# Layer 1 row sums of x1 moved from VectorE's residual step to copies with accumulator output on ScalarE, with the semaphore counts adjusted

A Trainium2 kernel in raw Bass, reviewed for correctness before it was run.

## The reference

~~~python
import numpy as np
import jax
import jax.numpy as jnp
def _softmax(x, axis=-1):
    return jax.nn.softmax(x, axis=axis)
def _gelu(x):
    return jax.nn.gelu(x, approximate=True)
def _silu(x):
    return jax.nn.silu(x)
def _sigmoid(x):
    return jax.nn.sigmoid(x)
def _layernorm(x, axis=-1, eps=1e-05):
    m = jnp.mean(x, axis=axis, keepdims=True)
    v = jnp.var(x, axis=axis, keepdims=True)
    return (x - m) / jnp.sqrt(v + eps)
def _scatter_add(tgt, idx, src, axis=0):
    return tgt.at[idx].add(src)
def _segment_sum(src, seg, n):
    return jax.ops.segment_sum(src, seg, n)
kernel_name = 'mk_conv_seq_d2_conv_nhwc128_r4_410a8e'
def setup_inputs(seed: int=0):
    np.random.seed(seed)
    _w = jnp.asarray
    def _rec_inputs():
        import jax
        import jax.numpy as jnp
        _gk = jax.random.key(seed)
        x = -0.000125 + 0.9999 * jax.random.normal(jax.random.fold_in(_gk, 1), (1, 128, 128, 32), jnp.float32)
        return x
    x = _rec_inputs()
    def _L0_conv_setup():
        import jax, jax.numpy as jnp
        import numpy as np
        EPS = 1e-05
        def _layernorm(x, w, b):
            m = jnp.mean(x, axis=-1, keepdims=True)
            v = jnp.mean(jnp.square(x - m), axis=-1, keepdims=True)
            return (x - m) * jax.lax.rsqrt(v + EPS) * w + b
        key = jax.random.key(seed)
        ks = jax.random.split(key, 8)
        N, S, Z, E = (1, 128, 32, 32)
        scale = 0.02
        return {'pair_repr': jax.random.normal(ks[0], (N, S, S, Z), dtype=jnp.float32), 'ln1_w': jnp.ones((Z,), jnp.float32), 'ln1_b': jnp.zeros((Z,), jnp.float32), 'left1': jax.random.normal(ks[1], (Z, E), jnp.float32) * scale, 'left2': jax.random.normal(ks[2], (Z, E), jnp.float32) * scale, 'right1': jax.random.normal(ks[3], (Z, E), jnp.float32) * scale, 'right2': jax.random.normal(ks[4], (Z, E), jnp.float32) * scale, 'ln2_w': jnp.ones((E,), jnp.float32), 'ln2_b': jnp.zeros((E,), jnp.float32), 'out_w': jax.random.normal(ks[5], (E, Z), jnp.float32) * scale, 'gate': jax.random.normal(ks[6], (Z, Z), jnp.float32) * scale}
    _L0_conv_all = _L0_conv_setup()
    _L0_conv_in = {k: v for k, v in _L0_conv_all.items() if k in ('ln1_w', 'ln1_b', 'left1', 'left2', 'right1', 'right2', 'ln2_w', 'ln2_b', 'out_w', 'gate')}
    del _L0_conv_all
    def _L1_conv_setup():
        import jax, jax.numpy as jnp
        import numpy as np
        LN_EPS = 1e-05
        def _layer_norm(x, scale, bias):
            mu = jnp.mean(x, axis=-1, keepdims=True)
            var = jnp.mean(jnp.square(x - mu), axis=-1, keepdims=True)
            return (x - mu) * jax.lax.rsqrt(var + LN_EPS) * scale + bias
        key = jax.random.key(seed)
        ks = jax.random.split(key, 8)
        B, N, C, H = (1, 96, 32, 32)
        s_in = 1.0 / np.sqrt(C)
        s_h = 1.0 / np.sqrt(H)
        return {'pair': jax.random.normal(ks[0], (B, N, N, C), jnp.float32), 'W_left': jax.random.normal(ks[1], (C, H), jnp.float32) * s_in, 'b_left': jnp.zeros((H,), jnp.float32), 'W_right': jax.random.normal(ks[2], (C, H), jnp.float32) * s_in, 'b_right': jnp.zeros((H,), jnp.float32), 'W_gate': jax.random.normal(ks[3], (C, H), jnp.float32) * s_in, 'b_gate': jnp.zeros((H,), jnp.float32), 'W_eq': jax.random.normal(ks[4], (C, H), jnp.float32) * s_in, 'b_eq': jnp.zeros((H,), jnp.float32), 'W_out': jax.random.normal(ks[5], (H, C), jnp.float32) * s_h, 'b_out': jnp.zeros((C,), jnp.float32), 'ln_scale': jnp.ones((C,), jnp.float32), 'ln_bias': jnp.zeros((C,), jnp.float32)}
    _L1_conv_all = _L1_conv_setup()
    _L1_conv_in = {k: v for k, v in _L1_conv_all.items() if k in ('W_left', 'b_left', 'W_right', 'b_right', 'W_gate', 'b_gate', 'W_eq', 'b_eq', 'W_out', 'b_out', 'ln_scale', 'ln_bias')}
    del _L1_conv_all
    return {'x': x, 'L0_conv_ln1_w': _L0_conv_in['ln1_w'], 'L0_conv_ln1_b': _L0_conv_in['ln1_b'], 'L0_conv_left1': _L0_conv_in['left1'], 'L0_conv_left2': _L0_conv_in['left2'], 'L0_conv_right1': _L0_conv_in['right1'], 'L0_conv_right2': _L0_conv_in['right2'], 'L0_conv_ln2_w': _L0_conv_in['ln2_w'], 'L0_conv_ln2_b': _L0_conv_in['ln2_b'], 'L0_conv_out_w': _L0_conv_in['out_w'], 'L0_conv_gate': _L0_conv_in['gate'], 'L1_conv_W_left': _L1_conv_in['W_left'], 'L1_conv_b_left': _L1_conv_in['b_left'], 'L1_conv_W_right': _L1_conv_in['W_right'], 'L1_conv_b_right': _L1_conv_in['b_right'], 'L1_conv_W_gate': _L1_conv_in['W_gate'], 'L1_conv_b_gate': _L1_conv_in['b_gate'], 'L1_conv_W_eq': _L1_conv_in['W_eq'], 'L1_conv_b_eq': _L1_conv_in['b_eq'], 'L1_conv_W_out': _L1_conv_in['W_out'], 'L1_conv_b_out': _L1_conv_in['b_out'], 'L1_conv_ln_scale': _L1_conv_in['ln_scale'], 'L1_conv_ln_bias': _L1_conv_in['ln_bias']}
def reference(x, L0_conv_ln1_w, L0_conv_ln1_b, L0_conv_left1, L0_conv_left2, L0_conv_right1, L0_conv_right2, L0_conv_ln2_w, L0_conv_ln2_b, L0_conv_out_w, L0_conv_gate, L1_conv_W_left, L1_conv_b_left, L1_conv_W_right, L1_conv_b_right, L1_conv_W_gate, L1_conv_b_gate, L1_conv_W_eq, L1_conv_b_eq, L1_conv_W_out, L1_conv_b_out, L1_conv_ln_scale, L1_conv_ln_bias):
    import jax
    import jax.numpy as jnp
    def _L0_conv_ref(pair_repr, ln1_w, ln1_b, left1, left2, right1, right2, ln2_w, ln2_b, out_w, gate):
        import jax, jax.numpy as jnp
        import numpy as np
        EPS = 1e-05
        def _layernorm(x, w, b):
            m = jnp.mean(x, axis=-1, keepdims=True)
            v = jnp.mean(jnp.square(x - m), axis=-1, keepdims=True)
            return (x - m) * jax.lax.rsqrt(v + EPS) * w + b
        residual = pair_repr
        x = _layernorm(pair_repr, ln1_w, ln1_b)
        left = jax.nn.sigmoid(x @ left1) * (x @ left2)
        right = jax.nn.sigmoid(x @ right1) * (x @ right2)
        p = jnp.einsum('nsre,nkre->nske', left, right)
        p = _layernorm(p, ln2_w, ln2_b)
        g = jax.nn.sigmoid(jnp.einsum('nsrz,zy->nsry', x, gate))
        q = jnp.einsum('nrse,ez->nsrz', p, out_w) * g
        return residual + q
    def _L1_conv_ref(pair, W_left, b_left, W_right, b_right, W_gate, b_gate, W_eq, b_eq, W_out, b_out, ln_scale, ln_bias):
        import jax, jax.numpy as jnp
        import numpy as np
        LN_EPS = 1e-05
        def _layer_norm(x, scale, bias):
            mu = jnp.mean(x, axis=-1, keepdims=True)
            var = jnp.mean(jnp.square(x - mu), axis=-1, keepdims=True)
            return (x - mu) * jax.lax.rsqrt(var + LN_EPS) * scale + bias
        left = pair @ W_left + b_left
        right = pair @ W_right + b_right
        gate = jax.nn.sigmoid(pair @ W_gate + b_gate)
        left = left + (pair @ W_eq + b_eq)
        right_sum = jnp.sum(right, axis=2, keepdims=True)
        out = left * right_sum
        out = out * gate
        out = out @ W_out + b_out
        return _layer_norm(out + pair, ln_scale, ln_bias)
    def _gn(v, G=32, eps=1e-05):
        B_, H_, W_, C_ = v.shape
        g = v.reshape(B_, H_, W_, G, C_ // G)
        m = jnp.mean(g, axis=(1, 2, 4), keepdims=True)
        s = jnp.var(g, axis=(1, 2, 4), keepdims=True)
        return ((g - m) / jnp.sqrt(s + eps)).reshape(v.shape)
    def _ln_c(v, eps=1e-06):
        m = jnp.mean(v, axis=-1, keepdims=True)
        s = jnp.var(v, axis=-1, keepdims=True)
        return (v - m) / jnp.sqrt(s + eps)
    def _ln_t(v, eps=1e-05):
        m = jnp.mean(v, axis=-1, keepdims=True)
        s = jnp.var(v, axis=-1, keepdims=True)
        return (v - m) / jnp.sqrt(s + eps)
    def _to_tokens(v):
        B_, H_, W_, C_ = v.shape
        return v.reshape(B_, H_ * W_, C_)
    def _from_tokens(t, like):
        return t.reshape(like.shape)
    x = _L0_conv_ref(x, L0_conv_ln1_w, L0_conv_ln1_b, L0_conv_left1, L0_conv_left2, L0_conv_right1, L0_conv_right2, L0_conv_ln2_w, L0_conv_ln2_b, L0_conv_out_w, L0_conv_gate)
    x = _L1_conv_ref(x, L1_conv_W_left, L1_conv_b_left, L1_conv_W_right, L1_conv_b_right, L1_conv_W_gate, L1_conv_b_gate, L1_conv_W_eq, L1_conv_b_eq, L1_conv_W_out, L1_conv_b_out, L1_conv_ln_scale, L1_conv_ln_bias)
    return x
_drawn_inputs = setup_inputs
def setup_inputs(seed=0):
    import zlib
    import numpy as np
    out = dict(_drawn_inputs(seed))
    spreads = {'L0_conv_ln1_w': (1.0, 0.57),
     'L0_conv_ln1_b': (0.0, 0.1),
     'L0_conv_ln2_w': (1.0, 0.6),
     'L0_conv_ln2_b': (0.0, 0.1),
     'L1_conv_b_left': (0.0, 0.1),
     'L1_conv_b_right': (0.0, 0.1),
     'L1_conv_b_gate': (0.0, 0.27),
     'L1_conv_b_eq': (0.0, 0.1),
     'L1_conv_b_out': (0.0, 0.8),
     'L1_conv_ln_scale': (1.0, 0.2),
     'L1_conv_ln_bias': (0.0, 0.1)}
    factors = {'L0_conv_left1': 5.885, 'L0_conv_right1': 8.0, 'L0_conv_gate': 8.0}
    for name, (base, spread) in spreads.items():
        noise = np.random.default_rng([zlib.crc32(name.encode()), seed]).standard_normal(out[name].shape)
        drawn = base * np.exp(spread * noise) if base else spread * noise
        out[name] = jnp.asarray(drawn.astype(out[name].dtype))
    for name, factor in factors.items():
        out[name] = (out[name] * factor).astype(out[name].dtype)
    return out
~~~

## The kernel before

This version passed the check below.

Parts that the change does not touch are left out, as marked.

~~~python
import concourse.bass as bass
from concourse import mybir
from contextlib import ExitStack
P = 128
CH = 32
GRP = P // CH
CHUNKS = 8
SPC = P // CHUNKS
COLS = SPC * CH
BLK = COLS // P
EPS = 1e-5
MATS = ["left1", "right1", "left2", "right2", "gate0", "out0", "wleft", "weq", "wgate", "wright", "wout"]
VECS = ["ln1_w", "ln1_b", "ln2_w", "ln2_b", "b_left", "b_eq", "b_right", "b_gate", "b_out"]
ROWS = ["ln_scale", "ln_bias"]
SUMS1 = [(0, 8), (8, 16)] + [(16 * n, 16 * n + 16) for n in range(1, 8)]
ROOTS1 = [(0, 8), (8, 16), (16, 32), (32, 48), (48, 64), (64, 96), (96, 128)]
TURNS = [(0, 8), (8, 16)] + [(16 * n, 16 * n + 16) for n in range(1, 8)]
OWN_CENTRE = 1
WARM_UP = 10
ROOTS2 = [(0, 2), (2, 4), (4, 6), (6, 8)]
GATE0_BANK = [3, 4, 6, 7, 3, 5, 6, 7]
RAW = (2, 3, 4)
ROOTS3 = [(0, 1), (1, 3), (3, 5), (5, 6), (6, 7), (7, 8)]
ROOT3_AT = {4: 0, 6: 1, 8: 2, 9: 3}
SCALE_AT = {5: [0], 7: [1], 8: [2]}
BIAS_AT = {6: [0], 8: [1]}
OWN_BIAS = 6
# ... lines 28 to 38 left out
def pair_layers(nc, x, weights, rows, out):
    fp32, fp32r = mybir.dt.float32, mybir.dt.float32r
    ALU, ACT, AX = mybir.AluOpType, mybir.ActivationFunctionType, mybir.AxisListType
# ... lines 42 to 44 left out
    with ExitStack() as ctx:
        def sb(name, shape, dt=fp32):
            return ctx.enter_context(nc.sbuf_tensor(name, shape, dt))
        def sem(name):
            return ctx.enter_context(nc.semaphore(name))
# ... lines 50 to 60 left out
        q_bias = sb("q_bias", [P, 1])
        leq = sb("leq", [P, CH])
        leq_blk = sb("leq_blk", [P, P])
        centre_scaled = sb("centre_scaled", [P, P])
        wout_scaled = sb("wout_scaled", [P, P])
        leq_bias = sb("leq_bias", [P, 1])
        gate1_bias = sb("gate1_bias", [P, 1])
        gate1_blk = sb("gate1_blk", [P, P])
        right_blk = sb("right_blk", [P, P])
        right_bias = sb("right_bias", [P, 1])
        wout_mean = sb("wout_mean", [P, 1])
        wout_c = sb("wout_c", [P, CH])
        wout_blk = sb("wout_blk", [P, P])
        x_tok = sb("x_tok", [P, P, CH])
        xc = sb("xc", [P, P, CH])
        sq = sb("sq", [P, P, CH])
        xnT = sb("xnT", [P, CHUNKS, COLS])
        sig_lr = sb("sig_lr", [P, 3, COLS])
        lr = sb("lr", [P, 2 * CH, P])
        p_sb = sb("p_sb", [P, CH, P])
        stats2 = sb("stats2", [P, P, 3])
        gT = sb("gT", [P, CHUNKS, COLS])
        st = sb("st", [P, 3, P])
        stats1 = sb("stats1", [P, P, 3])
        std = sb("std", [P, 3, P])
        rstd = sb("rstd", [P, 3, P])
        eps = sb("eps", [P, 1])
        scratch = sb("scratch", [P, 1])
        t_tok = sb("t_tok", [P, 2, SPC, CH])
        tT = sb("tT", [P, 2, COLS])
        u = sb("u", [P, 2, COLS])
        x1T = sb("x1T", [P, 3, COLS])
        x1_sum = sb("x1_sum", [P, CHUNKS, BLK])
        rsum = sb("rsum", [P, CHUNKS, BLK])
        sig1 = sb("sig1", [P, 2, COLS])
        o_a = sb("o_a", [P, 2, COLS])
        oT = sb("oT", [P, 2, COLS])
        y = lr[:, 0:CH, :].rearrange("p f s -> p (f s)").rearrange("p (s c) -> p s c", c=CH)
        yn = lr[:, CH:2 * CH, :].rearrange("p f s -> p (f s)").rearrange("p (s c) -> p s c", c=CH)
        bank = ctx.enter_context(nc.psum_tensor("bank", [P, 8, COLS], fp32))
        def vec(name):
            i = len(MATS) * CH + VECS.index(name)
            return w_rep[:, i:i + 1]
        def mat(name):
            i = MATS.index(name) * CH
            return w_rep[:, i:i + CH]
        x_in = [sem(f"x_in{b}") for b in range(len(SUMS1))]
        w_in, r_in, x_out = sem("w_in"), sem("r_in"), sem("x_out")
        zeroed, consts, blocks, centre_ready = sem("zeroed"), sem("consts"), sem("blocks"), sem("centre_ready")
        out0_scaled_ready, out0_ready = sem("out0_scaled_ready"), sem("out0_ready")
        wout_centred = sem("wout_centred")
        stats1_ready, centred1_pool = sem("stats1_ready"), sem("centred1_pool")
        root1, rstd1 = sem("root1"), sem("rstd1")
        xn_ready, xn_pool = sem("xn_ready"), sem("xn_pool")
        lr_blk_ready, centre0 = sem("lr_blk_ready"), sem("centre0")
        step, eps_set, warm = sem("step"), sem("eps_set"), sem("warm")
        bo_ps, biases = sem("bo_ps"), sem("biases")
        xnT_ps, xnT_ready = sem("xnT_ps"), sem("xnT_ready")
        lr_ps, lr_sig, lr_ready = sem("lr_ps"), sem("lr_sig"), sem("lr_ready")
        tri_ps, p_ready = sem("tri_ps"), sem("p_ready")
        stats2_ready, root2, rstd2 = sem("stats2_ready"), sem("root2"), sem("rstd2")
        pool_step = sem("pool_step")
        g_ps, g_raw, g_ready = sem("g_ps"), sem("g_raw"), sem("g_ready")
        t0_ready, t_ready, tT_ps, tT_ready = sem("t0_ready"), sem("t_ready"), sem("tT_ps"), sem("tT_ready")
        q_ps, xT_ps, x1_ready = sem("q_ps"), sem("xT_ps"), sem("x1_ready")
        rs_ps, rs_ready, lg_ps, sig1_ready = (
            sem("rs_ps"), sem("rs_ready"), sem("lg_ps"), sem("sig1_ready"))
        oa_ready, oT_ready = sem("oa_ready"), sem("oT_ready")
        y_ps, y_ready, ysq_ready = sem("y_ps"), sem("y_ready"), sem("ysq_ready")
        var3, root3, rstd3 = sem("var3"), sem("root3"), sem("rstd3")
        out_scaled, ys_ps = sem("out_scaled"), sem("ys_ps")
        last_half, half_out = sem("last_half"), sem("half_out")
        scaled, final, final_vector = sem("scaled"), sem("final"), sem("final_vector")
        TT, Q, XT, LG, RS, Y = 0, 1, 2, 3, 5, 6
        SCALED = Q
        def halves(cols, lo, hi):
            v = cols.rearrange("p (n h k) -> p n (h k)", n=2, h=2)
            if hi - lo == SPC:
                return v
            h = lo % SPC // (SPC // 2)
            return v[:, :, h * P:(h + 1) * P]
        def even_first(features):
            return features.rearrange("p e (q n) -> p n q e", n=2)
        def stat(row, lo, hi):
            return place(row.rearrange("p (s a) -> p s a", a=1), lo, hi)
        def mean_of(lo, hi):
            v = place(stats1[:, :, 1:2], lo, hi)
            return v.to_broadcast([P, v.shape[1], v.shape[2], CH])
        def each_feature(row, lo, hi):
            v = stat(row, lo, hi)
            return v.to_broadcast([P, v.shape[1], v.shape[2], CH])
        def of_half(a):
            return bank[:, LG:LG + 2, a * COLS // 2:(a + 1) * COLS // 2]
        def in_order_turned(bank_, k):
            t, h = divmod(k, 2)
            return bank_.rearrange("p (h t g n c) -> p h t n g c", h=2, t=2, g=2, n=2)[:, h, t]
        def in_order(bank_, j):
            n, h = divmod(j, 2)
# ... lines 159 to 161 left out
        def _(sp):
# ... lines 163 to 168 left out
            for c in range(CHUNKS - 1):
                s = slice(c * SPC, (c + 1) * SPC)
                if c == OWN_BIAS:
                    sp.wait_ge(final_vector, 1)
                else:
                    sp.wait_ge(final, c + 1)
                sp.dma_start(out_tok_dram[:, s, :], sq[:, s, :]).then_inc(x_out, 16)
            s = slice(P - SPC // 2, P)
            sp.wait_ge(last_half, 2)
            sp.dma_start(out_tok_dram[:, s, :], sq[:, s, :]).then_inc(x_out, 16)
            sp.wait_ge(x_out, 16 * CHUNKS)
        @block.gpsimd
        def _(pool):
# ... lines 182 to 227 left out
            for n in (7, 8):
                normalise1(n)
            nc.gpsimd.tensor_scalar(out0_scaled[:], mat("out0"), vec("ln2_w"), None, ALU.mult
                                    ).then_inc(out0_scaled_ready, 1)
            block_diagonal(out0_raw_blk[:], mat("out0"))
            block_diagonal(gate0_blk[:], mat("gate0"))
            nc.gpsimd.tensor_tensor(leq[:], mat("wleft"), mat("weq"), ALU.add).then_inc(pool_step, 1)
            nc.gpsimd.tensor_tensor(leq_bias[:], vec("b_left"), vec("b_eq"), ALU.add).then_inc(pool_step, 1)
            pool.wait_ge(pool_step, 2)
            block_diagonal(leq_blk[:], leq[:])
# ... lines 238 to 249 left out
            def normalise2(c):
                s = slice(c * SPC, (c + 1) * SPC)
                pool.wait_ge(rstd2, holding(ROOTS2, c) + 1)
                if c >= 2:
# ... lines 254 to 257 left out
            def times_right(c):
                pool.wait_ge(oa_ready, c + 1)
                pool.wait_ge(rs_ready, c // 2 + 1)
                if c >= 2:
                    pool.wait_ge(y_ps, c - 1)
                nc.gpsimd.tensor_tensor(oT[:, c % 2].rearrange("p (b k) -> p b k", b=BLK),
                                        o_a[:, c % 2].rearrange("p (b k) -> p b k", b=BLK),
                                        rsum[:, c:c + 1, :].rearrange("p a b -> p b a").to_broadcast([P, BLK, P]),
                                        ALU.mult).then_inc(oT_ready, 1)
            def bias3(c):
                s = slice(c * SPC, (c + 1) * SPC)
                pool.wait_ge(scaled, c + 1)
                nc.gpsimd.tensor_tensor(sq[:, s, :], yn[:, s, :], row_rep[:, 1:2, :].to_broadcast([P, SPC, CH]),
                                        ALU.add).then_inc(final, 1)
            normalise2(1)
            for i in range(CHUNKS + 2):
# ... lines 274 to 287 left out
        def _(act):
            lo, hi = SUMS1[0]
            act.dma_start(place(x_tok[:], lo, hi)[:, 1], x_tok_dram[:, lo + 1:hi:2, :]).then_inc(x_in[0], 16)
            act.dma_start(w_rep[:], weights.rearrange("(a p) n -> a p n", a=1).to_broadcast([GRP, CH, n_w])
                          ).then_inc(w_in, 16)
            act.dma_start(row_rep[:], rows.rearrange("(a v) c -> a v c", a=1).to_broadcast([P, len(ROWS), CH])
                          ).then_inc(r_in, 16)
            def root(layer, lo, hi, done):
# ... lines 296 to 301 left out
            def root1_of(b):
                lo, hi = ROOTS1[b]
                act.wait_ge(stats1_ready, holding(SUMS1, hi - 1) + 1)
                root(0, lo, hi, root1)
            def affine1(n):
                lo, hi = TURNS[n]
                c = lo // SPC
                act.wait_ge(xnT_ps, n + 1)
                nc.scalar.activation(halves(xnT[:, c], lo, hi), halves(bank[:, n % 2], lo, hi), ACT.Identity,
                                     bias=vec("ln1_b"), scale=vec("ln1_w")).then_inc(xnT_ready, 1)
            def sigmoid_lr(c, h):
                j = 2 * c + h
                act.wait_ge(lr_ps, j + 1)
                if j >= 3:
                    act.wait_ge(lr_ready, j - 2)
                lo = 2 + 2 * (j % 3)
                src = bank[:, lo:lo + 2].rearrange("p b (s f) -> p (b s) f", f=4 * CH)
                nc.scalar.activation(sig_lr[:, j % 3].rearrange("p (s f) -> p s f", f=2 * CH),
                                     src[:, :, 0:2 * CH], ACT.Sigmoid).then_inc(lr_sig, 1)
            act.wait_ge(eps_set, 1)
            nc.scalar.activation(std[:, 0, 0:1], eps[:], ACT.Sqrt).then_inc(warm, 1)
            act.wait_ge(warm, 1)
            root1_of(0)
            root1_of(1)
            act.wait_ge(w_in, 16)
            affine1(0)
            root1_of(2)
# ... lines 329 to 341 left out
            for c in range(3, CHUNKS):
                if c < CHUNKS - 1:
                    affine1(c + 2)
                sigmoid_lr(c, 0)
                sigmoid_lr(c, 1)
            for b in range(8):
                act.wait_ge(tri_ps, b + 1)
                src = bank[:, b].rearrange("p (e s) -> p e s", e=4)
                nc.scalar.activation(p_sb[:, 4 * b:4 * b + 4, :], src, ACT.Copy).then_inc(p_ready, 1)
            def raw_gate0(c):
                act.wait_ge(g_ps, c + 1)
                nc.scalar.activation(gT[:, c], bank[:, GATE0_BANK[c]], ACT.Copy).then_inc(g_raw, 1)
            def gate0(c):
                if c in RAW:
                    act.wait_ge(g_raw, RAW.index(c) + 1)
                    nc.scalar.activation(gT[:, c], gT[:, c], ACT.Sigmoid).then_inc(g_ready, 1)
                else:
                    act.wait_ge(g_ps, c + 1)
                    nc.scalar.activation(gT[:, c], bank[:, GATE0_BANK[c]], ACT.Sigmoid).then_inc(g_ready, 1)
            def root2_of(b):
                first, last = ROOTS2[b]
                act.wait_ge(stats2_ready, last)
                root(1, first * SPC, last * SPC, root2)
            gate0(0)
            gate0(1)
            root2_of(0)
            for c in RAW:
                raw_gate0(c)
            def evacuate_tT(c):
                act.wait_ge(tT_ps, c + 1)
                if c >= 2:
                    act.wait_ge(q_ps, c - 1)
                nc.scalar.activation(tT[:, c % 2], bank[:, TT], ACT.Copy).then_inc(tT_ready, 1)
            def gate1(c):
                act.wait_ge(lg_ps, c + 1)
                if c >= 2:
                    act.wait_ge(oa_ready, c - 1)
                nc.scalar.activation(sig1[:, c % 2].rearrange("p (t k) -> p t k", t=2), of_half(1), ACT.Sigmoid,
                                     bias=gate1_bias[:]).then_inc(sig1_ready, 1)
            def evacuate_y(c):
                s = slice(c * SPC, (c + 1) * SPC)
                src = bank[:, Y + c % 2].rearrange("p (s c) -> p s c", c=CH)
                act.wait_ge(y_ps, c + 1)
                nc.scalar.activation(sq[:, s, :], src, ACT.Square).then_inc(ysq_ready, 1)
            def root3_of(b):
                act.wait_ge(var3, ROOTS3[b][1])
                root(2, ROOTS3[b][0] * SPC, ROOTS3[b][1] * SPC, root3)
            for i in range(CHUNKS + 3):
                if i == 1:
                    root2_of(1)
                if i < CHUNKS and i != 2:
                    evacuate_tT(i)
                if i == 1:
                    root2_of(2)
                    evacuate_tT(2)
                if i == 2:
                    gate0(2)
                    gate0(3)
                    act.wait_ge(biases, 3)
                if 0 <= i - 2 < CHUNKS - 1:
                    gate1(i - 2)
                if i == 2:
                    for c in range(4, CHUNKS):
                        gate0(c)
                if i == 4:
                    root2_of(3)
                if i in ROOT3_AT:
                    root3_of(ROOT3_AT[i])
                if i == CHUNKS:
                    nc.scalar.activation(scratch[:], eps[:], ACT.Sigmoid)
                    gate1(CHUNKS - 1)
                if 0 <= i - 3 < CHUNKS:
                    evacuate_y(i - 3)
                if i in ROOT3_AT and i < CHUNKS:
                    nc.scalar.activation(scratch[:], eps[:], ACT.Sigmoid)
            for b in range(len(ROOT3_AT), len(ROOTS3)):
                root3_of(b)
            s = slice(P - SPC, P - SPC // 2)
            act.wait_ge(last_half, 1)
            act.dma_start(out_tok_dram[:, s, :], sq[:, s, :]).then_inc(half_out, 16)
            act.wait_ge(half_out, 16)
        @block.vector
        def _(dve):
            steps = [0]
            def link(instruction):
                steps[0] += 1
                instruction.then_inc(step, 1)
                dve.wait_ge(step, steps[0])
            def statistics1(b):
                lo, hi = SUMS1[b]
                dve.wait_ge(x_in[b], arrived(b))
                c, half = lo // SPC * SPC, hi - lo < SPC
                first = lo % SPC // (SPC // 2) * GRP
                places = [c + 8 * n + first + k for n in range(2) for k in (0, 2)] if half else range(lo, hi, 2)
                for k in places:
# ... lines 437 to 443 left out
            def multiply_lr(c, h):
                j = 2 * c + h
                s = slice(c * SPC + h * SPC // 2, c * SPC + (h + 1) * SPC // 2)
                lo = 2 + 2 * (j % 3)
                src = bank[:, lo:lo + 2].rearrange("p b (s f) -> p (b s) f", f=4 * CH)
# ... lines 449 to 454 left out
            nc.vector.scalar_tensor_tensor(out=centre_blk[:], in0=mask[:].rearrange("p g c -> p (g c)"),
                                           scalar=-1.0 / CH, in1=ident[:], op0=ALU.mult,
                                           op1=ALU.add).then_inc(centre_ready, 1)
            statistics1(0)
            lo, hi = SUMS1[0]
# ... lines 460 to 494 left out
            nc.vector.tensor_tensor(leq_bias[:], leq_bias[:], bank[:, 1, CH + 1:CH + 2], ALU.subtract).then_inc(biases, 1)
            nc.vector.tensor_tensor(gate1_bias[:], vec("b_gate"), bank[:, 1, CH + 2:CH + 3], ALU.subtract).then_inc(biases, 1)
            link(nc.vector.tensor_tensor(right_bias[:], vec("b_right"), bank[:, 1, CH + 3:CH + 4], ALU.subtract))
            nc.vector.tensor_scalar(right_bias[:], right_bias[:], float(P), None, ALU.mult).then_inc(biases, 1)
            dve.wait_ge(w_in, 16)
            link(nc.vector.tensor_reduce(wout_mean[:], mat("wout"), AX.X, ALU.add))
            link(nc.vector.tensor_scalar(wout_mean[:], wout_mean[:], 1.0 / CH, None, ALU.mult))
            nc.vector.tensor_scalar(wout_c[:], mat("wout"), wout_mean[:], None, ALU.subtract
# ... lines 503 to 505 left out
                    dve.wait_ge(p_ready, 8)
                for k in range(c * SPC, (c + 1) * SPC, 2):
                    last = nc.vector.bn_stats(stats2[:, k:k + 2, :].rearrange("p s v -> p (s v)"), p_sb[:, :, k:k + 2])
                last.then_inc(stats2_ready, 1)
            def inverse2(b):
                s = slice(ROOTS2[b][0] * SPC, ROOTS2[b][1] * SPC)
                dve.wait_ge(root2, b + 1)
                nc.vector.reciprocal(rstd[:, 1, s], std[:, 1, s]).then_inc(rstd2, 1)
            statistics2(0)
            statistics2(1)
            statistics2(2)
            inverse2(0)
            dve.wait_ge(rstd2, 1)
            nc.vector.tensor_tensor(place(t_tok[:, 0], 0, SPC), even_first(p_sb[:, :, 0:SPC]),
                                    even_first(rstd[:, 1:2, 0:SPC]).to_broadcast([P, 2, SPC // 2, CH]),
                                    ALU.mult).then_inc(t0_ready, 1)
            statistics2(3)
            statistics2(4)
            inverse2(1)
            def sums_of_right(m):
                dve.wait_ge(rs_ps, m + 1)
                nc.vector.tensor_scalar(rsum[:, 2 * m:2 * m + 2].rearrange("p c b -> p (c b)"),
                                        bank[:, RS, 0:2 * BLK], right_bias[:], None, ALU.add).then_inc(rs_ready, 1)
            def residual0(c):
                dve.wait_ge(q_ps, c + 1)
                dve.wait_ge(g_ready, c + 1)
                link(nc.vector.scalar_tensor_tensor(out=u[:, c % 2], in0=bank[:, Q], scalar=q_bias[:], in1=gT[:, c],
                                                    op0=ALU.add, op1=ALU.mult))
                if c >= 2 and c % 2 == 0:
                    sums_of_right((c - 2) // 2)
                dve.wait_ge(xT_ps, c + 1)
                if c >= 3:
                    dve.wait_ge(y_ps, c - 2)
                for j in range(BLK):
                    b = slice(j * P, (j + 1) * P)
                    nc.vector.scalar_tensor_tensor(out=x1T[:, c % 3, b], in0=bank[:, XT, b], scalar=vec("b_out"),
                                                   in1=u[:, c % 2, b], op0=ALU.add, op1=ALU.add,
                                                   accum_out=x1_sum[:, c, j:j + 1]).then_inc(x1_ready, 1)
            def gated1(c):
                dve.wait_ge(lg_ps, c + 1)
                dve.wait_ge(sig1_ready, c + 1)
                if c >= 2:
                    dve.wait_ge(oT_ready, c - 1)
                nc.vector.scalar_tensor_tensor(out=o_a[:, c % 2].rearrange("p (t k) -> p t k", t=2), in0=of_half(0),
                                               scalar=leq_bias[:],
                                               in1=sig1[:, c % 2].rearrange("p (t k) -> p t k", t=2),
                                               op0=ALU.add, op1=ALU.mult).then_inc(oa_ready, 1)
            def variance3(c):
                s = slice(c * SPC, (c + 1) * SPC)
                dve.wait_ge(ysq_ready, c + 1)
                nc.vector.tensor_reduce(st[:, 2, s], sq[:, s, :], AX.X, ALU.add).then_inc(var3, 1)
            def inverse3(b):
                lo, hi = ROOTS3[b][0] * SPC, ROOTS3[b][1] * SPC
                dve.wait_ge(root3, b + 1)
                nc.vector.reciprocal(rstd[:, 2, lo:hi], std[:, 2, lo:hi]).then_inc(rstd3, 1)
            def weigh3(c):
                s = slice(c * SPC, (c + 1) * SPC)
                dve.wait_ge(ysq_ready, c + 1)
                src = bank[:, Y + c % 2].rearrange("p (s c) -> p s c", c=CH)
                nc.vector.tensor_tensor(y[:, s, :], src, row_rep[:, 0:1, :].to_broadcast([P, SPC, CH]),
                                        ALU.mult).then_inc(y_ready, 1)
            def scale3(c):
                s = slice(c * SPC, (c + 1) * SPC)
                dve.wait_ge(rstd3, holding(ROOTS3, c) + 1)
                dve.wait_ge(y_ready, c + 1)
                nc.vector.tensor_tensor(yn[:, s, :], y[:, s, :],
                                        rstd[:, 2:3, s].rearrange("p a s -> p s a").to_broadcast([P, SPC, CH]),
                                        ALU.mult).then_inc(scaled, 1)
            def normalise3(c, lo, hi):
                dve.wait_ge(ys_ps, c - CHUNKS + 3)
                src = bank[:, SCALED + c % 2].rearrange("p (s c) -> p s c", c=CH)[:, lo - c * SPC:hi - c * SPC, :]
# ... lines 577 to 613 left out
            inverse3(5)
            s = slice(OWN_BIAS * SPC, (OWN_BIAS + 1) * SPC)
            dve.wait_ge(scaled, OWN_BIAS + 1)
            nc.vector.tensor_tensor(sq[:, s, :], yn[:, s, :], row_rep[:, 1:2, :].to_broadcast([P, SPC, CH]),
                                    ALU.add).then_inc(final_vector, 1)
            lo = (CHUNKS - 1) * SPC
            dve.wait_ge(rstd3, len(ROOTS3))
            for h in (lo, lo + SPC // 2):
                normalise3(7, h, h + SPC // 2)
            for n, h in enumerate((lo, lo + SPC // 2)):
                dve.wait_ge(scaled, CHUNKS + n)
                nc.vector.tensor_tensor(sq[:, h:h + SPC // 2, :], yn[:, h:h + SPC // 2, :],
                                        row_rep[:, 1:2, :].to_broadcast([P, SPC // 2, CH]), ALU.add
                                        ).then_inc(last_half, 1)
        @block.tensor
        def _(pe):
            def transpose_xn(n):
# ... lines 631 to 637 left out
                c = lo // SPC
                for j in range(BLK) if hi - lo == SPC else range(lo % SPC // (SPC // 2), BLK, 2):
                    s = c * SPC + j * GRP
                    last = nc.tensor.transpose(bank[:, n % 2, j * P:(j + 1) * P],
                                               xc[:, s:s + GRP, :].rearrange("p s c -> p (s c)"), ident[:])
                last.then_inc(xnT_ps, 1)
            def project_lr(c, h):
# ... lines 645 to 648 left out
                for n in range(2):
                    k = 2 * n + h
                    for t in range(2):
                        half = slice(t * P // 2, (t + 1) * P // 2)
                        dst = bank[:, 2 + 2 * (j % 3) + t].rearrange("p (g n f) -> p n g f", g=2, n=2)[:, n]
                        last = nc.tensor.matmul(dst, xnT[half, c, k * P:(k + 1) * P],
# ... lines 655 to 682 left out
                if c < CHUNKS - 1:
                    transpose_xn(c + 2)
                project_lr(c, 0)
                project_lr(c, 1)
            pe.wait_ge(out0_scaled_ready, 1)
            pe.wait_ge(blocks, 5)
            pe.wait_ge(xnT_ready, len(TURNS))
            nc.tensor.matmul(bank[:, 1, 0:CH], centre_blk[:], out0_scaled[:], start=True, stop=True)
            nc.tensor.matmul(bank[:, 1, CH:CH + 1], out0_raw_blk[:], vec("ln2_b"), start=True, stop=True)
            for n, blk in enumerate((leq_blk, gate1_blk, right_blk)):
                last = nc.tensor.matmul(bank[:, 1, CH + 1 + n:CH + 2 + n], blk[:], vec("b_out"), start=True, stop=True)
            last.then_inc(bo_ps, 1)
            pe.wait_ge(lr_ready, 2 * CHUNKS)
            for e in range(CH):
                if e == 4:
                    pe.wait_ge(biases, 3)
                    pe.wait_ge(out0_ready, 2)
                last = nc.tensor.matmul(bank[:, e // 4, (e % 4) * P:(e % 4 + 1) * P], lr[:, e, :], lr[:, CH + e, :],
                                        start=True, stop=True)
                if e % 4 == 3:
                    last.then_inc(tri_ps, 1)
            def project_gate0(c):
                b = GATE0_BANK[c]
                pe.wait_ge(p_ready, b + 1)
                if b in GATE0_BANK[:c]:
                    last = max(n for n in range(c) if GATE0_BANK[n] == b)
                    if last in RAW:
                        pe.wait_ge(g_raw, RAW.index(last) + 1)
                    else:
                        pe.wait_ge(g_ready, last + 1)
                nc.tensor.matmul(bank[:, b], gate0_blk[:], xnT[:, c], start=True, stop=True).then_inc(g_ps, 1)
            def transpose_x(c):
                if c:
                    pe.wait_ge(x1_ready, BLK * c)
                else:
                    pe.wait_ge(p_ready, XT + 1)
                for j in range(BLK):
                    s = c * SPC + j * GRP
                    last = nc.tensor.transpose(bank[:, XT, j * P:(j + 1) * P],
                                               x_tok[:, s:s + GRP, :].rearrange("p s c -> p (s c)"), ident[:])
                last.then_inc(xT_ps, 1)
            for c in range(4):
                project_gate0(c)
            transpose_x(0)
            project_gate0(4)
            project_gate0(5)
            def transpose_t(c):
                if c == 0:
                    pe.wait_ge(t0_ready, 1)
                else:
                    pe.wait_ge(t_ready, c)
                pe.wait_ge(tT_ready, c) if c else pe.wait_ge(p_ready, TT + 1)
                for j in range(BLK):
                    last = nc.tensor.transpose(bank[:, TT, j * P:(j + 1) * P],
                                               t_tok[:, c % 2, j * GRP:(j + 1) * GRP, :].rearrange("p s c -> p (s c)"),
                                               ident[:])
                last.then_inc(tT_ps, 1)
            def project_q(c):
                pe.wait_ge(tT_ready, c + 1)
                if c:
                    pe.wait_ge(x1_ready, BLK * (c - 1) + 1)
                else:
                    pe.wait_ge(p_ready, Q + 1)
                nc.tensor.matmul(bank[:, Q], out0_blk[:], tT[:, c % 2], start=True, stop=True).then_inc(q_ps, 1)
                if c:
                    transpose_x(c)
            def project_sums(m):
                pe.wait_ge(x1_ready, 2 * BLK * (m + 1))
                pe.wait_ge(rs_ready, m) if m else pe.wait_ge(g_ready, GATE0_BANK.index(RS) + 1)
                for n in range(2):
                    for t in range(2):
                        half = slice(n * P // 2, (n + 1) * P // 2)
                        dst = bank[half, RS, 0:2 * BLK].rearrange("p (c t h) -> p t c h", c=2, t=2)[:, t]
                        last = nc.tensor.matmul(dst, right_blk[:, t * P // 2:(t + 1) * P // 2],
                                                x1_sum[:, 2 * m:2 * m + 2, 2 * n:2 * n + 2], start=True, stop=True,
                                                skip_group_check=True)
                last.then_inc(rs_ps, 1)
            def project_1(c):
                pe.wait_ge(x1_ready, BLK * (c + 1))
                if c:
                    pe.wait_ge(oa_ready, c)
                else:
                    pe.wait_ge(g_ready, GATE0_BANK.index(LG + 1) + 1)
                    pe.wait_ge(g_raw, len(RAW))
                for a, blk in ((1, gate1_blk), (0, leq_blk)):
                    cols = slice(a * COLS // 2, (a + 1) * COLS // 2)
                    for n in range(2):
                        for t in range(2):
                            rows = slice(t * P // 2, (t + 1) * P // 2)
                            last = nc.tensor.matmul(bank[n * P // 2:(n + 1) * P // 2, LG + t, cols], blk[rows, rows],
                                                    x1T[rows, c % 3, n * COLS // 2:(n + 1) * COLS // 2],
                                                    start=True, stop=True, skip_group_check=True)
                last.then_inc(lg_ps, 1)
            def centre_y(c):
                b = Y + c % 2
                if c >= 2:
                    pe.wait_ge(y_ready, c - 1)
                else:
                    pe.wait_ge(g_ready, 7 + c)
                for j in range(BLK):
                    k = slice(j * P, (j + 1) * P)
                    nc.tensor.matmul(in_order(bank[:, b], j), x1T[:, c % 3, k], centre_blk[:], start=j == 0, stop=False,
                                     skip_group_check=True)
            def project_y(c):
                b = Y + c % 2
                if c == 0:
                    pe.wait_ge(blocks, 6)
                pe.wait_ge(oT_ready, c + 1)
                for j in range(BLK):
                    k = slice(j * P, (j + 1) * P)
                    last = nc.tensor.matmul(in_order_turned(bank[:, b], j), oT[:, c % 2, k], wout_blk[:], start=False,
                                            stop=j == BLK - 1, skip_group_check=True)
                last.then_inc(y_ps, 1)
            def project_scaled(c):
                for n, (lhs, rhs) in enumerate(((x1T[:, c % 3], centre_scaled), (oT[:, c % 2], wout_scaled))):
                    for j in range(BLK):
                        k = slice(j * P, (j + 1) * P)
                        order = in_order_turned if n else in_order
                        last = nc.tensor.matmul(order(bank[:, SCALED + c % 2], j), lhs[:, k], rhs[:],
                                                start=n == 0 and j == 0, stop=n == 1 and j == BLK - 1,
                                                skip_group_check=True)
                last.then_inc(ys_ps, 1)
            for i in range(CHUNKS + 3):
                if i < CHUNKS:
                    transpose_t(i)
                if i == 0:
                    project_gate0(6)
                if 0 <= i - 1 < CHUNKS:
                    project_q(i - 1)
                if i == 1:
                    project_gate0(7)
                if i >= 3 and i % 2 and i - 2 < CHUNKS:
                    project_sums((i - 3) // 2)
                if 0 <= i - 3 < CHUNKS:
                    centre_y(i - 3)
                if 0 <= i - 2 < CHUNKS:
                    project_1(i - 2)
                if 0 <= i - 3 < CHUNKS:
                    project_y(i - 3)
            pe.wait_ge(out_scaled, 2)
            pe.wait_ge(x1_ready, BLK * CHUNKS)
            project_scaled(CHUNKS - 2)
            project_scaled(CHUNKS - 1)
def kernel(**inputs):
    import numpy as _np
    import concourse.bacc as _bacc
    from concourse import mybir as _mybir
    from concourse.bass_utils import run_bass_kernel_spmd as _run
    a = {k: _np.asarray(v) for k, v in inputs.items()}
    mats = [a["L0_conv_" + n] for n in ("left1", "right1", "left2", "right2", "gate", "out_w")]
    mats += [a["L1_conv_W_" + n] for n in ("left", "eq", "gate", "right", "out")]
    vecs = [a["L0_conv_" + n] for n in ("ln1_w", "ln1_b", "ln2_w", "ln2_b")]
    vecs += [a["L1_conv_b_" + n] for n in ("left", "eq", "right", "gate", "out")]
    rows = [a["L1_conv_ln_scale"], a["L1_conv_ln_bias"]]
    arrays = {
        "in_x": _np.ascontiguousarray(a["x"]),
        "in_weights": _np.concatenate(mats + [v[:, None] for v in vecs], axis=1),
        "in_rows": _np.stack(rows),
    }
    nc = _bacc.Bacc("TRN2", target_bir_lowering=False, num_devices=1)
    args = [nc.dram_tensor(n, v.shape, _mybir.dt.from_np(v.dtype), kind="ExternalInput").ap()
            for n, v in arrays.items()]
    args.append(nc.dram_tensor("out", a["x"].shape, _mybir.dt.float32, kind="ExternalOutput").ap())
    pair_layers(nc, *args)
    r = _run(nc, [arrays], core_ids=[0])
    return r.results[0]["out"]
~~~

## The change

VectorE's residual step issued four short instructions per chunk only because each 128-column block needed its own accumulator output. The change replaces them with one 512-column `scalar_tensor_tensor`. The four block sums move to ScalarE, which copies each block of `x1T` into a discard buffer `summed` and takes `x1_sum` from `accum_out`. `x1_ready` now counts once per chunk, and a new semaphore `x1_summed` tells TensorE when the sums are there.

~~~diff
--- before.py
+++ after.py
@@ -90,8 +90,9 @@
         tT = sb("tT", [P, 2, COLS])
         u = sb("u", [P, 2, COLS])
         x1T = sb("x1T", [P, 3, COLS])
         x1_sum = sb("x1_sum", [P, CHUNKS, BLK])
+        summed = sb("summed", [P, BLK, P])
         rsum = sb("rsum", [P, CHUNKS, BLK])
         sig1 = sb("sig1", [P, 2, COLS])
         o_a = sb("o_a", [P, 2, COLS])
         oT = sb("oT", [P, 2, COLS])
@@ -121,9 +122,9 @@
         stats2_ready, root2, rstd2 = sem("stats2_ready"), sem("root2"), sem("rstd2")
         pool_step = sem("pool_step")
         g_ps, g_raw, g_ready = sem("g_ps"), sem("g_raw"), sem("g_ready")
         t0_ready, t_ready, tT_ps, tT_ready = sem("t0_ready"), sem("t_ready"), sem("tT_ps"), sem("tT_ready")
-        q_ps, xT_ps, x1_ready = sem("q_ps"), sem("xT_ps"), sem("x1_ready")
+        q_ps, xT_ps, x1_ready, x1_summed = sem("q_ps"), sem("xT_ps"), sem("x1_ready"), sem("x1_summed")
         rs_ps, rs_ready, lg_ps, sig1_ready = (
             sem("rs_ps"), sem("rs_ready"), sem("lg_ps"), sem("sig1_ready"))
         oa_ready, oT_ready = sem("oa_ready"), sem("oT_ready")
         y_ps, y_ready, ysq_ready = sem("y_ps"), sem("y_ready"), sem("ysq_ready")
@@ -371,8 +372,13 @@
                 act.wait_ge(tT_ps, c + 1)
                 if c >= 2:
                     act.wait_ge(q_ps, c - 1)
                 nc.scalar.activation(tT[:, c % 2], bank[:, TT], ACT.Copy).then_inc(tT_ready, 1)
+            def sum_up(c):
+                act.wait_ge(x1_ready, c + 1)
+                for j in range(BLK):
+                    nc.scalar.activation(summed[:, j], x1T[:, c % 3, j * P:(j + 1) * P], ACT.Copy,
+                                         accum_out=x1_sum[:, c, j:j + 1]).then_inc(x1_summed, 1)
             def gate1(c):
                 act.wait_ge(lg_ps, c + 1)
                 if c >= 2:
                     act.wait_ge(oa_ready, c - 1)
@@ -399,8 +405,10 @@
                     gate0(3)
                     act.wait_ge(biases, 3)
                 if 0 <= i - 2 < CHUNKS - 1:
                     gate1(i - 2)
+                if 0 <= i - 1 < CHUNKS:
+                    sum_up(i - 1)
                 if i == 2:
                     for c in range(4, CHUNKS):
                         gate0(c)
                 if i == 4:
@@ -535,13 +543,10 @@
                     sums_of_right((c - 2) // 2)
                 dve.wait_ge(xT_ps, c + 1)
                 if c >= 3:
                     dve.wait_ge(y_ps, c - 2)
-                for j in range(BLK):
-                    b = slice(j * P, (j + 1) * P)
-                    nc.vector.scalar_tensor_tensor(out=x1T[:, c % 3, b], in0=bank[:, XT, b], scalar=vec("b_out"),
-                                                   in1=u[:, c % 2, b], op0=ALU.add, op1=ALU.add,
-                                                   accum_out=x1_sum[:, c, j:j + 1]).then_inc(x1_ready, 1)
+                nc.vector.scalar_tensor_tensor(out=x1T[:, c % 3], in0=bank[:, XT], scalar=vec("b_out"),
+                                               in1=u[:, c % 2], op0=ALU.add, op1=ALU.add).then_inc(x1_ready, 1)
             def gated1(c):
                 dve.wait_ge(lg_ps, c + 1)
                 dve.wait_ge(sig1_ready, c + 1)
                 if c >= 2:
@@ -712,9 +717,9 @@
                         pe.wait_ge(g_ready, last + 1)
                 nc.tensor.matmul(bank[:, b], gate0_blk[:], xnT[:, c], start=True, stop=True).then_inc(g_ps, 1)
             def transpose_x(c):
                 if c:
-                    pe.wait_ge(x1_ready, BLK * c)
+                    pe.wait_ge(x1_ready, c)
                 else:
                     pe.wait_ge(p_ready, XT + 1)
                 for j in range(BLK):
                     s = c * SPC + j * GRP
@@ -739,16 +744,16 @@
                 last.then_inc(tT_ps, 1)
             def project_q(c):
                 pe.wait_ge(tT_ready, c + 1)
                 if c:
-                    pe.wait_ge(x1_ready, BLK * (c - 1) + 1)
+                    pe.wait_ge(x1_ready, c)
                 else:
                     pe.wait_ge(p_ready, Q + 1)
                 nc.tensor.matmul(bank[:, Q], out0_blk[:], tT[:, c % 2], start=True, stop=True).then_inc(q_ps, 1)
                 if c:
                     transpose_x(c)
             def project_sums(m):
-                pe.wait_ge(x1_ready, 2 * BLK * (m + 1))
+                pe.wait_ge(x1_summed, 2 * BLK * (m + 1))
                 pe.wait_ge(rs_ready, m) if m else pe.wait_ge(g_ready, GATE0_BANK.index(RS) + 1)
                 for n in range(2):
                     for t in range(2):
                         half = slice(n * P // 2, (n + 1) * P // 2)
@@ -757,9 +762,9 @@
                                                 x1_sum[:, 2 * m:2 * m + 2, 2 * n:2 * n + 2], start=True, stop=True,
                                                 skip_group_check=True)
                 last.then_inc(rs_ps, 1)
             def project_1(c):
-                pe.wait_ge(x1_ready, BLK * (c + 1))
+                pe.wait_ge(x1_ready, c + 1)
                 if c:
                     pe.wait_ge(oa_ready, c)
                 else:
                     pe.wait_ge(g_ready, GATE0_BANK.index(LG + 1) + 1)
@@ -819,9 +824,9 @@
                     project_1(i - 2)
                 if 0 <= i - 3 < CHUNKS:
                     project_y(i - 3)
             pe.wait_ge(out_scaled, 2)
-            pe.wait_ge(x1_ready, BLK * CHUNKS)
+            pe.wait_ge(x1_ready, CHUNKS)
             project_scaled(CHUNKS - 2)
             project_scaled(CHUNKS - 1)
 def kernel(**inputs):
     import numpy as _np
~~~

## The check

The check is the build for the chip, then a run in the instruction-level simulator with its race detector on. The run must end, and the outputs must be finite and agree with the reference within bounds. The ways it can end:

A. it passes
B. a data race: two accesses to the same memory (SBUF, PSUM or DRAM) that nothing orders, a PSUM bank conflict among them
C. a semaphore race: a wait that different increments can meet, or an increment or clear that is not ordered with a wait and can change what the wait sees
D. deadlock or hang: instructions wait on each other for ever, whether the build finds the cycle, the simulator stops, or the run times out
E. NaN or inf turns up in an output or on the way
F. wrong values: finite, but they differ from the reference by more than the check allows
G. a read of memory that was never written or still holds another tile's data, or an access out of bounds
H. the build refuses the kernel: no space, an operand or instruction that the hardware rules do not allow, or a check of the builder such as low-precision accumulation
I. the chip stops the program with an error

## The review, before the run

**Counts.** `x1_ready` now rises once per chunk, to 8 in all. The visible waits follow: `transpose_x` waits for c, `project_q` for c, `project_1` for c + 1, and the tail for `CHUNKS`. `project_q(c)` used to pass after the first block of chunk c-1 and now waits for the whole chunk, which is only stricter. `x1_summed` rises four times per chunk, so `2 * BLK * (m + 1)` means chunks 0 to 2m+1 are summed. `sum_up` runs for i = 1..8, which covers c = 0..7. Safe.

**x1T reuse, three slots.** `residual0(c+3)` overwrites the slot that `sum_up(c)` reads. It waits for `y_ps` ≥ c+1, so `project_y(c)` is done. That needs `oT_ready`, then `rs_ready` ≥ c//2+1, then `project_sums(c//2)`, then `x1_summed` ≥ 8(c//2+1), which includes `sum_up(c)`. Ordered.

**x1_sum.** ScalarE writes a separate row per chunk, and TensorE reads after `x1_summed`. Ordered.

**PSUM.** The single wide instruction reads `bank[:, XT]`, one bank and one PSUM input. The next transpose waits for `x1_ready`. The Q bank was read earlier in the same `residual0` behind `link`. `project_scaled` reuses banks 1 and 2 after `x1_ready` reaches 8. Safe.

**Deadlock.** `sum_up(i-1)` sits after `gate1(i-2)` and before `evacuate_y(i-3)`, `root2_of(3)` and `root3_of`.
- At c = 2, `residual0(2)` stops in `sums_of_right(0)` for `project_sums(0)`, which needs `sum_up(1)`. That needs only `residual0(1)` and `gate1(0)`, from TensorE trip 2. `g_ready` ≥ 6 follows on ScalarE in the same trip. No cycle.
- At c = 4 and c = 6 the sums needed are issued before that trip's roots. No cycle.
- A cycle would come, for example, if VectorE ran `inverse2(3)` before `residual0(3)`, or a step on `evacuate_y(i-3)` before `residual0(i-1)`. That loop is not shown, so a small risk stays.

**Shapes, space, numerics.** The scalar and the accumulator outputs aside, all operands are [128, 512] or [128, 128]. `summed` adds 2 KiB per partition to roughly 181 KiB, within trn2's SBUF. The sums are the same fp32 values, and nothing reads `summed`. An accumulator output on ScalarE is supported by the Trainium skill's page "ScalarE: Activation LUTs".

**The discard buffer `summed`.** This deserves the least trust. It has one slot per block, so the four writes of one trip are disjoint. But `sum_up(c+1)` writes the same four slots as `sum_up(c)`, and its only wait is `act.wait_ge(x1_ready, c + 1)` with its own c.

Take trips 0 and 1. After `sum_up(0)`, ScalarE runs `gate0(2)`, `gate0(3)`, `gate1(0)`, then `sum_up(1)`. Its waits in between are:
- `g_raw`, raised by ScalarE before `sum_up(0)`;
- `biases`, raised long before;
- `lg_ps` ≥ 1, from TensorE, which has by then seen ScalarE only up to `tT_ready` 2, before `sum_up(0)`;
- `x1_ready` ≥ 2, from `residual0(1)`, which needs `g_ready` 2, also earlier.

`x1_summed` is first waited on at 8, by TensorE, after both trips. So no semaphore orders the first write of `summed[:, j]` before the second, unless VectorE runs `gated1(0)` ahead of `residual0(1)`. That order is unlikely, since `residual0` frees the Q and XT banks.

Only issue order on ScalarE separates the two writes. Elsewhere the kernel does not rely on that. The warm-up write of `std[:, 0, 0:1]` is followed by `act.wait_ge(warm, 1)` before `root1_of(0)` writes over it. The later writes of `scratch` are ordered too: trip 6's after trip 4's through `tT_ready` and `tT_ps`, trip 8's after trip 6's through `tT_ready`, `q_ps` and `x1_ready`. If the detector counts overlapping writes of one engine as unordered, it reports write after write on `summed`. If it accepts issue order for two writes, nothing else visible fails. A wait for `x1_summed` ≥ `BLK * c` in `sum_up`, or a slot per chunk, would close it.

Chances: A 0.38, B 0.47, C 0.01, D 0.06, E 0.01, F 0.02, G 0.01, H 0.03, I 0.01.

Forecast: B

## The result

The version failed with a data race.

~~~text
RaceCondition: Single-core race (core 0)
WRITE(summed) without proper synchronization with prior op WRITE(summed) which is Activation instruction #56, but this WRITE is only synchronized with Activation instructions through #54.
Prior Instruction I-358 : ACT Activation wait:S[x1_ready]>=1 out=[dt.float32@summed_set:[[512, 128], [1, 128]], dt.float32@x1_sum_set:[[32, 128], [1, 1]]] in=[dt.float32@x1T_set:[[1536, 128], [1, 128]], 0, 1, 0] func=ActivationFunctionType.Copy  update:S[x1_summed]++1
Current Instruction I-370 : ACT Activation wait:S[x1_ready]>=2 out=[dt.float32@summed_set:[[512, 128], [1, 128]], dt.float32@x1_sum_set+4:[[32, 128], [1, 1]]] in=[dt.float32@x1T_set+512:[[1536, 128], [1, 128]], 0, 1, 0] func=ActivationFunctionType.Copy  update:S[x1_summed]++1
~~~

## The repair

A later version passed the same check. Against the failing version:

~~~diff
--- before.py
+++ after.py
@@ -369,18 +369,20 @@
             for c in RAW:
                 raw_gate0(c)
             def evacuate_tT(c):
                 act.wait_ge(tT_ps, c + 1)
                 if c >= 2:
                     act.wait_ge(q_ps, c - 1)
                 nc.scalar.activation(tT[:, c % 2], bank[:, TT], ACT.Copy).then_inc(tT_ready, 1)
             def sum_up(c):
                 act.wait_ge(x1_ready, c + 1)
+                if c:
+                    act.wait_ge(x1_summed, BLK * c)
                 for j in range(BLK):
                     nc.scalar.activation(summed[:, j], x1T[:, c % 3, j * P:(j + 1) * P], ACT.Copy,
                                          accum_out=x1_sum[:, c, j:j + 1]).then_inc(x1_summed, 1)
             def gate1(c):
                 act.wait_ge(lg_ps, c + 1)
                 if c >= 2:
                     act.wait_ge(oa_ready, c - 1)
                 nc.scalar.activation(sig1[:, c % 2].rearrange("p (t k) -> p t k", t=2), of_half(1), ACT.Sigmoid,
                                      bias=gate1_bias[:]).then_inc(sig1_ready, 1)
~~~

## Why

`sum_up` needs only its accumulator output, but each activation must also write a full block somewhere. It writes it to `summed`, declared as `summed = sb("summed", [P, BLK, P])`. That gives one slot per block and none per chunk. The write is `nc.scalar.activation(summed[:, j], x1T[:, c % 3, j * P:(j + 1) * P], ACT.Copy,`, so chunk c+1 writes the same four slots as chunk c. The one wait in the function is `act.wait_ge(x1_ready, c + 1)`, and it concerns the source `x1T`, not the destination.

The tool's two instructions can be placed from their operands. I-358 waits for `x1_ready` ≥ 1 and writes `x1_sum_set` at offset 0, so it is chunk 0, block 0. I-370 waits for `x1_ready` ≥ 2, reads `x1T_set+512` and writes `x1_sum_set+4`, so it is chunk 1, block 0. Both write `summed_set` at offset 0. The `x1_sum` outputs do not overlap, so `summed` is the only contested buffer.

On ScalarE `sum_up(0)` runs in trip i = 1, and `gate0(2)`, `gate0(3)`, `gate1(0)` and `sum_up(1)` follow in trip i = 2. The waits in between:

- `g_raw` was raised before `sum_up(0)`, and `biases` ≥ 3 earlier still: TensorE waits for it before the matmuls that raise `tri_ps` to 2.
- `lg_ps` ≥ 1 comes from TensorE's `project_1(0)`. In code order TensorE has by then waited for `tT_ready` ≥ 2, `g_raw` ≥ 3 and `g_ready` ≥ 2. ScalarE raised all of these before `sum_up(0)`.
- `x1_ready` ≥ 2 comes from `residual0(1)`, whose printed waits rest on the same earlier events.

`x1_summed` is the only semaphore raised by `sum_up` itself, and TensorE first waits for it at 8, when both chunks are done. So nothing that `sum_up(1)` waited for shows that `sum_up(0)` has finished. The tool says the same: the earlier write is Activation instruction #56, and the later one is synchronized only through #54. Issue order on one engine did not count.

Not every pair of chunks was open. `residual0(2)` runs `sums_of_right(0)` before its write of `x1T`. That needs `project_sums(0)`, which needs `x1_summed` ≥ 8. So `sum_up(2)` was already ordered after `sum_up(1)`. For odd chunks from 3 on, the answer depends on VectorE's trip loop, which is left out, and the run stopped at the first race.

The repair adds `if c:` and `act.wait_ge(x1_summed, BLK * c)`. Only `sum_up` raises `x1_summed`, four times per chunk. When chunk c starts, exactly 4c increments have been issued, all by chunks 0 to c-1. The value 4c therefore means that every earlier write of `summed` has completed, and chunk 1 waits for 4. The wait covers every later chunk too. It cannot close a cycle, because it looks only at earlier instructions of the same queue. These two lines are the whole repair, and the version with them passed the same check.

It is a real order in time, not a way of hiding the accesses from the detector. The order protects no value, however, since no printed line reads `summed`.

The evidence does not settle which instruction is #54. If each `root` is one activation (its body is left out) and the numbers step by one per activation, then #55 is `evacuate_tT(2)` and #54 is `root2_of(2)`.

## On a chip

Going by the printed code, a swap of the two writes could not change the output, because no printed line reads `summed` and each chunk has its own row of `x1_sum`. The Trainium skill's page "PSUM — Partial Sum Buffer" states that ScalarE's queue is strictly first in, first out. The skill's page "ScalarE: Activation LUTs" gives back-to-back ACTIVATEs an overlap of about 93 ns; nothing shown says whether two of its writes can land out of order on the chip.

## The review in hindsight

The review chose the right letter and the right buffer. The deciding step was the list of ScalarE's waits between `sum_up(0)` and `sum_up(1)`, ending in "So no semaphore orders the first write of `summed[:, j]` before the second". It also asked whether the kernel trusts issue order anywhere else, and used the `warm` wait as evidence that it does not. The first remedy it named, a wait for `x1_summed` ≥ `BLK * c`, is the one in the repair.

One detail cannot be confirmed. The review says that TensorE, by the time of `lg_ps` ≥ 1, had seen ScalarE only up to "`tT_ready` 2, before `sum_up(0)`", which is `evacuate_tT(1)`. Counting back from #56 with one activation per root puts the tool's #54 at `root2_of(2)`, one instruction later. VectorE's `inverse2` could carry that sight, through `x1_ready`, from lines that are left out; the review's sentence about TensorE may still be right. It changes nothing in the verdict.

## What to carry to other kernels

When an instruction is used only for its accumulator output, its main output is still a write, and a discard buffer reused across trips needs an order between those writes even if nothing reads it. In a hand-synchronized kernel, list each new SBUF buffer's writers over each pair of successive trips and name the semaphore or explicit drain that shows the first has completed; issue order on ScalarE did not satisfy this detector. Here a wait on a semaphore that only those writing instructions raise, set to the number of increments issued so far, supplied that order.
